# A change to a kernel

A Trainium2 kernel in Tile for eight cores. Each change is traced through the code before it is run; then its result is given, and at the end why.

## The reference

~~~python
import numpy as np
import jax
import jax.numpy as jnp
def _softmax(x, axis=-1):
    return jax.nn.softmax(x, axis=axis)
def _gelu(x):
    return jax.nn.gelu(x, approximate=True)
def _silu(x):
    return jax.nn.silu(x)
def _sigmoid(x):
    return jax.nn.sigmoid(x)
def _layernorm(x, axis=-1, eps=1e-05):
    m = jnp.mean(x, axis=axis, keepdims=True)
    v = jnp.var(x, axis=axis, keepdims=True)
    return (x - m) / jnp.sqrt(v + eps)
def _scatter_add(tgt, idx, src, axis=0):
    return tgt.at[idx].add(src)
def _segment_sum(src, seg, n):
    return jax.ops.segment_sum(src, seg, n)
kernel_name = 'mk_prb_d1_jaxref_r4_a5c8c1'
def setup_float32(seed: int=0):
    np.random.seed(seed)
    _w = jnp.asarray
    def _L0_attn_setup():
        import jax, jax.numpy as jnp
        import numpy as np
        import math
        NUM_HEADS = 8
        EMB = 256
        HEAD_DIM = 128
        B, T = (1, 1024)
        def sinusoidal_pe(T, d, dtype=jnp.float32):
            pos = jnp.arange(T, dtype=dtype)[:, None]
            inv_freq = jnp.exp(-math.log(10000.0) * jnp.arange(0, d, 2, dtype=dtype) / d)
            ang = pos * inv_freq[None, :]
            pe = jnp.zeros((T, d), dtype=dtype)
            pe = pe.at[:, 0::2].set(jnp.sin(ang))
            pe = pe.at[:, 1::2].set(jnp.cos(ang))
            return pe
        key = jax.random.key(0)
        ks = jax.random.split(key, 6)
        s = lambda fan_in: 1.0 / math.sqrt(fan_in)
        x = jax.random.normal(ks[0], (B, T, EMB), dtype=jnp.float32)
        Wq = jax.random.normal(ks[1], (EMB, NUM_HEADS * HEAD_DIM), dtype=jnp.float32) * s(EMB)
        bq = jax.random.normal(ks[2], (NUM_HEADS * HEAD_DIM,), dtype=jnp.float32) * s(EMB)
        Wkv = jax.random.normal(ks[3], (EMB, 2 * HEAD_DIM), dtype=jnp.float32) * s(EMB)
        bkv = jax.random.normal(ks[4], (2 * HEAD_DIM,), dtype=jnp.float32) * s(EMB)
        Wo = jax.random.normal(ks[5], (NUM_HEADS * HEAD_DIM, EMB), dtype=jnp.float32) * s(NUM_HEADS * HEAD_DIM)
        return {'x': x, 'Wq': Wq, 'bq': bq, 'Wkv': Wkv, 'bkv': bkv, 'Wo': Wo}
    _L0_attn_in = _L0_attn_setup()
    def _L0_ffn_setup():
        import jax, jax.numpy as jnp
        import numpy as np
        DIM = 256
        def _reference_tuple_inner(x, W_r, W_k, W_v, mu_r, mu_k):
            B, T, C = x.shape
            x_prev = jnp.concatenate([jnp.zeros((B, 1, C), x.dtype), x[:, :-1, :]], axis=1)
            xr = mu_r * x + (1.0 - mu_r) * x_prev
            xk = mu_k * x + (1.0 - mu_k) * x_prev
            r = jax.nn.sigmoid(jnp.einsum('btc,dc->btd', xr, W_r))
            k = jnp.einsum('btc,dc->btd', xk, W_k)
            k_act = jnp.square(jax.nn.relu(k))
            out = r * jnp.einsum('btc,dc->btd', k_act, W_v)
            new_state = x[:, -1, :]
            return (out, new_state)
        key = jax.random.key(0)
        ks = jax.random.split(key, 6)
        B, T, C = (8, 512, DIM)
        x = jax.random.normal(ks[0], (B, T, C), dtype=jnp.float32)
        s = 1.0 / np.sqrt(C)
        W_r = jax.random.uniform(ks[1], (C, C), jnp.float32, -s, s)
        W_k = jax.random.uniform(ks[2], (C, C), jnp.float32, -s, s)
        W_v = jax.random.uniform(ks[3], (C, C), jnp.float32, -s, s)
        mu_r = jax.random.uniform(ks[4], (C,), jnp.float32)
        mu_k = jax.random.uniform(ks[5], (C,), jnp.float32)
        return {'x': x, 'W_r': W_r, 'W_k': W_k, 'W_v': W_v, 'mu_r': mu_r, 'mu_k': mu_k}
    _L0_ffn_in = _L0_ffn_setup()
    _d = {'L0_attn_x': _L0_attn_in['x'], 'L0_attn_Wq': _L0_attn_in['Wq'], 'L0_attn_bq': _L0_attn_in['bq'], 'L0_attn_Wkv': _L0_attn_in['Wkv'], 'L0_attn_bkv': _L0_attn_in['bkv'], 'L0_attn_Wo': _L0_attn_in['Wo'], 'L0_ffn_W_r': _L0_ffn_in['W_r'], 'L0_ffn_W_k': _L0_ffn_in['W_k'], 'L0_ffn_W_v': _L0_ffn_in['W_v'], 'L0_ffn_mu_r': _L0_ffn_in['mu_r'], 'L0_ffn_mu_k': _L0_ffn_in['mu_k']}
    _x0 = _d['L0_attn_x']
    _d['L0_attn_x'] = jax.random.normal(jax.random.fold_in(jax.random.key(0), 1), (8, 1024, 256), dtype=_x0.dtype)
    del _x0
    return _d
def reference_float32(L0_attn_x, L0_attn_Wq, L0_attn_bq, L0_attn_Wkv, L0_attn_bkv, L0_attn_Wo, L0_ffn_W_r, L0_ffn_W_k, L0_ffn_W_v, L0_ffn_mu_r, L0_ffn_mu_k):
    def _L0_attn_ref(x, Wq, bq, Wkv, bkv, Wo):
        import jax, jax.numpy as jnp
        import numpy as np
        import math
        NUM_HEADS = 8
        EMB = 256
        HEAD_DIM = 128
        B, T = (1, 1024)
        def sinusoidal_pe(T, d, dtype=jnp.float32):
            pos = jnp.arange(T, dtype=dtype)[:, None]
            inv_freq = jnp.exp(-math.log(10000.0) * jnp.arange(0, d, 2, dtype=dtype) / d)
            ang = pos * inv_freq[None, :]
            pe = jnp.zeros((T, d), dtype=dtype)
            pe = pe.at[:, 0::2].set(jnp.sin(ang))
            pe = pe.at[:, 1::2].set(jnp.cos(ang))
            return pe
        Bsz, Tlen, E = x.shape
        q = (x @ Wq + bq).reshape(Bsz, Tlen, NUM_HEADS, HEAD_DIM)
        kv = x @ Wkv + bkv
        k, v = (kv[..., :HEAD_DIM], kv[..., HEAD_DIM:])
        q = jnp.transpose(q, (0, 2, 1, 3))
        pe = sinusoidal_pe(Tlen, HEAD_DIM, x.dtype)
        q = q + pe[None, None, :, :]
        k = k + pe[None, :, :]
        scale = 1.0 / math.sqrt(HEAD_DIM)
        scores = jnp.einsum('bhqd,bkd->bhqk', q, k) * scale
        causal = jnp.tril(jnp.ones((Tlen, Tlen), dtype=bool))
        scores = jnp.where(causal[None, None, :, :], scores, jnp.finfo(scores.dtype).min)
        probs = jax.nn.softmax(scores, axis=-1)
        attn = jnp.einsum('bhqk,bkd->bhqd', probs, v)
        out = jnp.transpose(attn, (0, 2, 1, 3)).reshape(Bsz, Tlen, NUM_HEADS * HEAD_DIM)
        return out @ Wo
    def _L0_ffn_ref(x, W_r, W_k, W_v, mu_r, mu_k):
        import jax, jax.numpy as jnp
        import numpy as np
        DIM = 256
        def _reference_tuple_inner(x, W_r, W_k, W_v, mu_r, mu_k):
            B, T, C = x.shape
            x_prev = jnp.concatenate([jnp.zeros((B, 1, C), x.dtype), x[:, :-1, :]], axis=1)
            xr = mu_r * x + (1.0 - mu_r) * x_prev
            xk = mu_k * x + (1.0 - mu_k) * x_prev
            r = jax.nn.sigmoid(jnp.einsum('btc,dc->btd', xr, W_r))
            k = jnp.einsum('btc,dc->btd', xk, W_k)
            k_act = jnp.square(jax.nn.relu(k))
            out = r * jnp.einsum('btc,dc->btd', k_act, W_v)
            new_state = x[:, -1, :]
            return (out, new_state)
        return _reference_tuple_inner(x, W_r, W_k, W_v, mu_r, mu_k)[0]
    x = L0_attn_x
    xn = _layernorm(x, axis=-1)
    x = x + _L0_attn_ref(xn, L0_attn_Wq, L0_attn_bq, L0_attn_Wkv, L0_attn_bkv, L0_attn_Wo) + _L0_ffn_ref(xn, L0_ffn_W_r, L0_ffn_W_k, L0_ffn_W_v, L0_ffn_mu_r, L0_ffn_mu_k)
    return x
_drawn_inputs = setup_float32
def setup_float32(seed=0):
    import zlib
    import numpy as np
    out = dict(_drawn_inputs(seed))
    spreads = {}
    factors = {'L0_attn_bq': 4.922, 'L0_ffn_W_r': 3.247, 'L0_ffn_mu_r': 6.534}
    for name, (base, spread) in spreads.items():
        noise = np.random.default_rng([zlib.crc32(name.encode()), seed]).standard_normal(out[name].shape)
        drawn = base * np.exp(spread * noise) if base else spread * noise
        out[name] = jnp.asarray(drawn.astype(out[name].dtype))
    for name, factor in factors.items():
        out[name] = (out[name] * factor).astype(out[name].dtype)
    return out
def setup_inputs():
    return {k: jnp.asarray(v).astype(jnp.bfloat16) for k, v in setup_float32(0).items()}
def reference(**inputs):
    out = reference_float32(**{k: v.astype(jnp.float32) for k, v in inputs.items()})
    return jax.tree.map(lambda v: v.astype(jnp.bfloat16), out)
~~~

## The kernel

This version passes the check below. Lines that stand in the diff are not repeated here, as marked.

~~~python
import math
import numpy as np
import concourse.bass as bass
import concourse.tile as tile
from concourse import mybir
from concourse.kernels.custom_comms.operand import get_peer_info
from concourse.kernels.custom_comms.mesh import tile_mesh_allgather_device
from concourse.libnrt import ArmIdentity
BF16 = mybir.dt.bfloat16
I32 = mybir.dt.int32
F32 = mybir.dt.float32
ACTF = mybir.ActivationFunctionType
ALU = mybir.AluOpType
PE, ACT, DVE, POOL, SP = (
    mybir.EngineType.PE,
    mybir.EngineType.Activation,
    mybir.EngineType.DVE,
    mybir.EngineType.Pool,
    mybir.EngineType.SP,
)
T, E, H, D = 1024, 256, 8, 128
NT = T // 128
SCALE = 1.0 / math.sqrt(D)
# ... lines 24 to 30 stand in the diff
    pos = np.arange(T, dtype=np.float32)[:, None]
    inv = np.exp(-math.log(10000.0) * np.arange(0, D, 2, dtype=np.float32) / D).astype(np.float32)
    ang = pos * inv[None, :]
    pe = np.zeros((T, D), np.float32)
    pe[:, 0::2] = np.sin(ang)
    pe[:, 1::2] = np.cos(ang)
    return np.ascontiguousarray(pe.T)
def _core_table():
    arms = [ArmIdentity(k, n=512) for k in range(512)]
    return {(a.pa.node_id, a.logical % 128): a.pa for a in arms}
def kernel(tc: tile.TileContext, ins: dict, outs: list) -> None:
    import ml_dtypes
    nc = tc.nc
    out = outs[0]
    x = ins["L0_attn_x"][0]
    cores = _core_table()
    pe_np = _pe_table().astype(ml_dtypes.bfloat16)
    pe_dram = nc.inline_tensor(pe_np, name="pe_table")
    from contextlib import ExitStack
# ... lines 50 to 89 stand in the diff
        nc.vector.memset(vaug[:, :, D : D + 1], 1.0)
# ... lines 91 to 101 stand in the diff
        mv = cst.tile([128, NT, 2], F32, name="mv")
        rstd = cst.tile([128, NT], F32, name="rstd")
        kT = cst.tile([128, T], BF16, name="kT")
# ... lines 105 to 139 stand in the diff
                for c in range(2):
                    nc.tensor.matmul(
                        pv[:, i, :], xT[:, c, 1 + t * 128 : 1 + (t + 1) * 128], wkv[:, c, D : 2 * D],
                        start=c == 0, stop=c == 1,
                    )
            nc.vector.tensor_tensor(
                vaug[:, hf * 4 : hf * 4 + 4, 0:D], pv[:], bv[:].unsqueeze(1).to_broadcast([128, 4, D]), ALU.add
            )
        def q_half(hf, h):
            cs = slice(hf * 512, (hf + 1) * 512)
            pq = ps_m.tile([128, 512], F32, name="m")
            for c in range(2):
                nc.tensor.matmul(
# ... lines 153 to 159 stand in the diff
                for c in range(2):
                    nc.tensor.transpose(
                        pt[:, c, do * 128 : (do + 1) * 128], wffn[:, i, do, c * 128 : (c + 1) * 128], ident[:]
                    )
            if i == 2:
# ... lines 165 to 171 stand in the diff
            nc.gpsimd.tensor_tensor(d[:], xT[:, :, 1 + a : 513 + a], xT[:, :, a : 512 + a], ALU.subtract)
            res = []
            for i in range(2):
# ... lines 175 to 269 stand in the diff
            ne = wrk.tile([128, NT * H], BF16, name="ne", bufs=1)
            nc.vector.tensor_tensor(ne[:], recs[:], cl[:], ALU.not_equal)
            pc = ps_m.tile([128, NT * H], F32, name="m")
            nc.tensor.matmul(pc[:], ones[:], ne[:], start=True, stop=True)
            with nc.allow_low_precision("row counts are small integers"):
                nc.vector.tensor_reduce(out=flag[:], in_=pc[:], axis=mybir.AxisListType.X, op=ALU.max)
            cc.remote_dma_broadcast_einops(
                flags[:], flag[:], remote_sem=cc.sems[len(SENDS)], repeat="R p f -> S p R f"
            )
        def safe_path():
            mask = cst.tile([128, 1920], F32, name="sf_mask")
            nc.gpsimd.memset(mask[:], 0.0)
            nc.gpsimd.affine_select(
                out=mask[:], in_=mask[:], pattern=[[-1, 1920]], compare_op=ALU.is_ge,
                fill=-1e30, base=896, channel_multiplier=1,
            )
            mine_all = cst.tile([128, NT * E], BF16, name="sf_mine")
            every = cst.tile([128, 8, NT * E], BF16, name="sf_every")
            with tc.For_i(0, NT, 1) as qi:
                with tc.For_i(0, H, 1) as hi:
                    sc = cst.tile([128, T], F32, name="sf_sc")
                    for c in range(2):
                        ps = ps_m.tile([128, 512], F32, name="m")
                        nc.tensor.matmul(
                            ps[:], qT[:, bass.ds(hi, 1), bass.ds(qi * 128, 128)].rearrange("p a b -> p (a b)"),
                            kT[:, c * 512 : (c + 1) * 512], start=True, stop=True,
                        )
                        nc.vector.tensor_tensor(
                            sc[:, c * 512 : (c + 1) * 512], ps[:],
                            mask[:, bass.ds(896 + c * 512 - qi * 128, 512)], ALU.add,
                        )
                    mx = cst.tile([128, 1], F32, name="sf_mx")
                    nc.vector.tensor_reduce(out=mx[:], in_=sc[:], axis=mybir.AxisListType.X, op=ALU.max)
                    nc.vector.tensor_scalar(mx[:], mx[:], -SCALE, None, ALU.mult)
                    pr = cst.tile([128, T], BF16, name="sf_p")
                    den = cst.tile([128, 1], F32, name="sf_den")
                    nc.scalar.activation(pr[:], sc[:], ACTF.Exp, bias=mx[:], scale=SCALE, accum_out=den[:])
                    nc.vector.reciprocal(den[:], den[:])
                    tp = ps_m.tile([128, NT, 128], BF16, name="m")
                    for j in range(NT):
                        nc.tensor.transpose(tp[:, j, :], pr[:, j * 128 : (j + 1) * 128], ident[:])
                    pT = cst.tile([128, NT, 128], BF16, name="sf_pT")
                    nc.vector.tensor_copy(pT[:], tp[:])
                    o = ps_m.tile([128, D], F32, name="m")
                    for j in range(NT):
                        nc.tensor.matmul(o[:], pT[:, j, :], vaug[:, j, 0:D], start=j == 0, stop=j == NT - 1)
                    on = cst.tile([128, D], BF16, name="sf_on")
                    nc.vector.tensor_scalar(on[:], o[:], den[:], None, ALU.mult)
                    to = ps_m.tile([128, 128], BF16, name="m")
                    nc.tensor.transpose(to[:], on[:], ident[:])
                    oT = cst.tile([128, 128], BF16, name="sf_oT")
                    nc.vector.tensor_copy(oT[:], to[:])
                    po = ps_m.tile([128, E], F32, name="m")
                    nc.tensor.matmul(
                        po[:], oT[:], wo[:, bass.ds(hi, 1), :].rearrange("p a b -> p (a b)"), start=True, stop=True
                    )
                    yq = y[:, bass.ds(qi, 1), :].rearrange("p a b -> p (a b)")
                    nc.vector.tensor_tensor(yq, yq, po[:], ALU.add)
            nc.vector.tensor_copy(mine_all[:], y[:].rearrange("p a b -> p (a b)"))
            tile_mesh_allgather_device(
                tc, every[:], mine_all[:], "R p f -> S p R f", replica_groups=[list(range(8))]
            )
            for t in range(NT):
                nc.sync.dma_start(
                    out=out.rearrange("b (t p) e -> p b t e", p=128)[:, :, t, :],
                    in_=every[:, :, t * E : (t + 1) * E],
                )
        with tc.collective(
# ... lines 338 to 344 stand in the diff
                    me = cores[(arm.pa.node_id, arm.logical % 128)]
                    if rank == 0:
                        total = 0
                        for r in range(1, 8):
                            src = cores[(arm.pa.node_id, base + r)]
# ... lines 350 to 357 stand in the diff
                            recv[i][:, rank, :], mine[i][:], remote_sem=cc.sems[i],
                            pid=info.peer_pid, routing_id=info.peer_routing_id,
# ... lines 360 to 410 stand in the diff
            nc.vector.tensor_reduce(out=any_bad[:], in_=flags[:, :, 0], axis=mybir.AxisListType.X, op=ALU.max)
        bad = nc.values_load(any_bad[0:1, 0:1])
        with tc.If(bad > 0, preferred_fallthrough_block=False):
            safe_path()
~~~

## The check

Each version is built for the chip and then run in the instruction-level simulator with its race detector on. The run must end, and the outputs must be finite and agree with the reference within bounds. A version can fail by a data race, a semaphore race, a deadlock, NaN or inf, wrong values, a read of memory that it has not written, or a refusal by the build. The simulator fills memory that was never written with NaN and refuses most reads of bytes that still belong to an earlier tile. Tile gives a tile its slot at its first write; tiles of one tag take their slots in the order in which the code first writes them, while other ready work may be reordered; a deadlock over slots is found when the kernel is built. The race detector takes semaphore waits and drains, with what follows from them, as order. Queue order serves between TensorE's matmuls and transposes, except in the row-tile case below; on another engine it does not order a compute instruction's write after an earlier compute instruction's read, whatever the distance. It also counts as data races, when nothing orders them, two engines on one PSUM bank and 32-partition quadrant, reads included; two matmuls from different row tiles of one tiling mode into one bank and quadrant; and two Pool instructions in which different Q7 cores both read or both write the same 16 partitions, the cores being counted from each operand's start partition. A wait on an engine's compute instruction covers its earlier compute instructions. Most reads of SBUF or PSUM bytes last written under another tensor's name are refused, padding included.

## Change 1, to the kernel above

~~~diff
--- before.py
+++ after.py
@@ -24,7 +24,8 @@
 EPS = 1e-5
 HGROUPS = [(0, 3), (3, 3), (6, 2)]
 REC_LO, REC_HI = 1e-25, 1e25
-SENDS = [(0, 2), (2, 2), (4, 2), (6, 1), (7, 1)]
+ORDER = [1, 2, 3, 4, 5, 6, 7, 0]
+SENDS = [(1, 2), (3, 2), (5, 2), (7, 1), (0, 1)]
 def input_shard_spec():
     return {"L0_attn_x": (("core_a", "core_b", "hbm"), None, None)}
 def _pe_table():
@@ -50,40 +51,44 @@
     with ExitStack() as es:
         cst = es.enter_context(tc.sbuf_pool(name="cst", bufs=1))
         wrk = es.enter_context(tc.sbuf_pool(name="wrk", bufs=2))
-        pts = es.enter_context(tc.sbuf_pool(name="pts", bufs=6))
+        pts = es.enter_context(tc.sbuf_pool(name="pts", bufs=8))
         ps_s = es.enter_context(tc.psum_pool(name="ps_s", bufs=2))
         ps_o = es.enter_context(tc.psum_pool(name="ps_o", bufs=2))
         ps_m = es.enter_context(tc.psum_pool(name="ps_m", bufs=2))
         x_sb = cst.tile([128, NT, E], BF16, name="x_sb")
         xr_ = x.rearrange("(t p) e -> p t e", p=128)
-        nc.sync.dma_start(out=x_sb[:, 0:4, :], in_=xr_[:, 0:4, :])
         wkv = cst.tile([128, 2, 256], BF16, name="wkv")
-        nc.scalar.dma_start(out=wkv[:], in_=ins["L0_attn_Wkv"].rearrange("(c p) n -> p c n", p=128))
         wq = cst.tile([128, 2, H * D], BF16, name="wq")
-        nc.scalar.dma_start(out=wq[:], in_=ins["L0_attn_Wq"].rearrange("(c p) n -> p c n", p=128))
         pe = cst.tile([128, T], BF16, name="pe")
+        rows = cst.tile([16, 128], BF16, name="rows")
+        bv = cst.tile([128, D], BF16, name="bv")
+        wffn = cst.tile([128, 3, 2, 256], BF16, name="wffn")
+        wo = cst.tile([128, H, E], BF16, name="wo")
+        nc.sync.dma_start(out=x_sb[:, 0:2, :], in_=xr_[:, 0:2, :])
+        nc.scalar.dma_start(out=x_sb[:, 2:4, :], in_=xr_[:, 2:4, :])
+        nc.sync.dma_start(out=wkv[:], in_=ins["L0_attn_Wkv"].rearrange("(c p) n -> p c n", p=128))
+        nc.scalar.dma_start(out=rows[0:8, :], in_=ins["L0_attn_bq"].rearrange("(h d) -> h d", d=D))
         nc.sync.dma_start(out=pe[:], in_=pe_dram[:, :])
+        nc.scalar.dma_start(out=rows[8:10, :], in_=ins["L0_attn_bkv"].rearrange("(c d) -> c d", d=D))
+        nc.sync.dma_start(out=wq[:], in_=ins["L0_attn_Wq"].rearrange("(c p) n -> p c n", p=128))
+        nc.scalar.dma_start(out=rows[10:12, :], in_=ins["L0_ffn_mu_r"].rearrange("(c d) -> c d", d=128))
         nc.sync.dma_start(out=x_sb[:, 4:8, :], in_=xr_[:, 4:8, :])
-        bq = cst.tile([128, H], BF16, name="bq")
-        nc.gpsimd.dma_start(out=bq[:], in_=ins["L0_attn_bq"].rearrange("(h d) -> d h", d=D))
-        bkv = cst.tile([128, 2], BF16, name="bkv")
-        nc.gpsimd.dma_start(out=bkv[:], in_=ins["L0_attn_bkv"].rearrange("(c d) -> d c", d=D))
-        bv = cst.tile([128, D], BF16, name="bv")
-        nc.gpsimd.dma_start(out=bv[:], in_=ins["L0_attn_bkv"][D : 2 * D].partition_broadcast(128))
-        mu = cst.tile([128, 2, 2], BF16, name="mu")
-        nc.gpsimd.dma_start(out=mu[:, 0, :], in_=ins["L0_ffn_mu_r"].rearrange("(c d) -> d c", d=128))
-        nc.gpsimd.dma_start(out=mu[:, 1, :], in_=ins["L0_ffn_mu_k"].rearrange("(c d) -> d c", d=128))
-        wffn = cst.tile([128, 3, 2, 256], BF16, name="wffn")
+        nc.scalar.dma_start(out=rows[12:14, :], in_=ins["L0_ffn_mu_k"].rearrange("(c d) -> c d", d=128))
         for i, nme in enumerate(("L0_ffn_W_r", "L0_ffn_W_k", "L0_ffn_W_v")):
             nc.sync.dma_start(out=wffn[:, i], in_=ins[nme].rearrange("(c p) n -> p c n", p=128))
-        wo = cst.tile([128, H, E], BF16, name="wo")
         nc.sync.dma_start(out=wo[:], in_=ins["L0_attn_Wo"].rearrange("(h d) e -> d h e", d=D))
+        ones = cst.tile([128, 128], BF16, name="ones")
+        nc.vector.memset(ones[:], 1.0)
+        mhalf = cst.tile([128, 2], F32, name="mhalf")
+        nc.gpsimd.memset(mhalf[:], -0.5)
+        warm = cst.tile([128, 512], BF16, name="warm")
+        nc.vector.memset(warm[:], 0.0)
         ident = cst.tile([128, 128], BF16, name="ident")
-        nc.gpsimd.memset(ident[:], 1.0)
         nc.gpsimd.affine_select(
-            out=ident[:], in_=ident[:], pattern=[[-1, 128]], compare_op=ALU.is_equal,
+            out=ident[:], in_=ones[:], pattern=[[-1, 128]], compare_op=ALU.is_equal,
             fill=0.0, base=0, channel_multiplier=1,
         )
+        nc.gpsimd.dma_start(out=bv[:], in_=ins["L0_attn_bkv"][D : 2 * D].partition_broadcast(128))
         xT = cst.tile([128, 2, T + 2], BF16, name="xT")
         nc.vector.memset(xT[:, :, 0:1], 0.0)
         vaug = cst.tile([128, NT, D + 1], BF16, name="vaug")
@@ -91,11 +96,9 @@
         recv = []
         for i, (q0, n) in enumerate(SENDS):
             r = cst.tile([128, 8, n * E], BF16, name=f"recv{i}")
-            nc.gpsimd.memset(r[:].bitcast(F32), 0.0)
+            (nc.vector if i < 2 else nc.gpsimd).memset(r[:].bitcast(F32), 0.0)
             recv.append(r)
         recs = cst.tile([128, NT * H], F32, name="recs")
-        ones = cst.tile([128, 128], BF16, name="ones")
-        nc.vector.memset(ones[:], 1.0)
         flag = cst.tile([128, 1], I32, name="flag")
         flags = cst.tile([128, 8, 1], I32, name="flags")
         mine = [cst.tile([128, n * E], BF16, name=f"mine{i}") for i, (q0, n) in enumerate(SENDS)]
@@ -105,35 +108,48 @@
         qT = cst.tile([128, H, T], BF16, name="qT")
         y = cst.tile([128, NT, E], F32, name="y")
         wT = cst.tile([128, 3, 2, 256], BF16, name="wT")
-        def ln_half(hf):
-            t0 = hf * 4
-            for t in range(t0, t0 + 4):
+        cols = cst.tile([128, 16], F32, name="cols")
+        def warm_up(n):
+            pw = ps_m.tile([128, 512], F32, name="m")
+            for _ in range(n):
+                nc.tensor.matmul(pw[:], warm[:, 0:128], warm[:], start=True, stop=True)
+        def ln_stats(t0):
+            for t in (t0, t0 + 1):
                 st = wrk.tile([128, 6], F32, name="st", bufs=4)
                 nc.vector.bn_stats(out=st[:], in_=x_sb[:, t, :])
                 nc.vector.bn_aggr(out=mv[:, t, :], in_=st[:])
-            lv = wrk.tile([128, 4], F32, name="lv")
-            nc.vector.tensor_scalar(lv[:], mv[:, t0 : t0 + 4, 1], EPS, None, ALU.add)
-            nc.scalar.activation(lv[:], lv[:], ACTF.Ln)
-            nc.scalar.activation(rstd[:, t0 : t0 + 4], lv[:], ACTF.Exp, scale=-0.5)
-            pt = ps_m.tile([128, 2, 512], BF16, name="m")
-            for t in range(t0, t0 + 4):
-                xn = wrk.tile([128, E], BF16, name="xn", bufs=4)
+            ve = wrk.tile([128, 2], F32, name="ve")
+            nc.gpsimd.tensor_scalar(ve[:], mv[:, t0 : t0 + 2, 1], EPS, None, ALU.add)
+            nc.gpsimd.tensor_tensor(rstd[:, t0 : t0 + 2], ve[:], mhalf[:], ALU.pow)
+            res = []
+            for t in (t0, t0 + 1):
+                xn = wrk.tile([128, E], BF16, name="xn", bufs=8)
                 nc.vector.tensor_scalar(
                     xn[:], x_sb[:, t, :], mv[:, t, 0:1], rstd[:, t : t + 1], ALU.subtract, ALU.mult
                 )
+                res.append(xn)
+            return res
+        def ln_transpose(t0, xns):
+            pt = ps_m.tile([128, 2, 256], BF16, name="m")
+            for i, xn in enumerate(xns):
                 for c in range(2):
                     nc.tensor.transpose(
-                        pt[:, c, (t - t0) * 128 : (t - t0 + 1) * 128], xn[:, c * 128 : (c + 1) * 128], ident[:]
-                    )
-            nc.scalar.copy(out=xT[:, :, 1 + hf * 512 : 1 + (hf + 1) * 512], in_=pt[:])
-        def kv_half(hf):
+                        pt[:, c, i * 128 : (i + 1) * 128], xn[:, c * 128 : (c + 1) * 128], ident[:]
+                    )
+            nc.scalar.copy(out=xT[:, :, 1 + t0 * 128 : 1 + (t0 + 2) * 128], in_=pt[:])
+        def bias_cols():
+            pt = ps_m.tile([128, 16], BF16, name="m")
+            nc.tensor.transpose(pt[:, 0:14], rows[0:14, :], ident[0:14, 0:14])
+            nc.scalar.copy(out=cols[:, 0:14], in_=pt[:, 0:14])
+        def k_half(hf):
             cs = slice(hf * 512, (hf + 1) * 512)
             pk = ps_m.tile([128, 512], F32, name="m")
             for c in range(2):
                 nc.tensor.matmul(
                     pk[:], wkv[:, c, 0:D], xT[:, c, 1 + hf * 512 : 1 + (hf + 1) * 512], start=c == 0, stop=c == 1
                 )
-            nc.vector.scalar_tensor_tensor(kT[:, cs], pk[:], bkv[:, 0:1], pe[:, cs], ALU.add, ALU.add)
+            nc.vector.scalar_tensor_tensor(kT[:, cs], pk[:], cols[:, 8:9], pe[:, cs], ALU.add, ALU.add)
+        def v_half(hf):
             pv = ps_m.tile([128, 4, D], F32, name="m")
             for i in range(4):
                 t = hf * 4 + i
@@ -153,7 +169,7 @@
                     pq[:], wq[:, c, h * D : (h + 1) * D], xT[:, c, 1 + hf * 512 : 1 + (hf + 1) * 512],
                     start=c == 0, stop=c == 1,
                 )
-            nc.vector.scalar_tensor_tensor(qT[:, h, cs], pq[:], bq[:, h : h + 1], pe[:, cs], ALU.add, ALU.add)
+            nc.vector.scalar_tensor_tensor(qT[:, h, cs], pq[:], cols[:, h : h + 1], pe[:, cs], ALU.add, ALU.add)
         def w_transpose(i):
             pt = ps_m.tile([128, 2, 256], BF16, name="m")
             for do in range(2):
@@ -165,7 +181,7 @@
                 nc.scalar.mul(out=wT[:, i], in_=pt[:], mul=0.5)
             else:
                 nc.scalar.copy(out=wT[:, i], in_=pt[:])
-        mixes = {}
+        mixes, kacts, tanhs = {}, {}, {}
         def mix(hf):
             a = hf * 512
             d = wrk.tile([128, 2, 512], BF16, name="dx")
@@ -175,95 +191,47 @@
                 m = wrk.tile([128, 2, 512], BF16, name=f"mix{i}")
                 for c in range(2):
                     nc.vector.scalar_tensor_tensor(
-                        m[:, c, :], d[:, c, :], mu[:, i, c : c + 1], xT[:, c, a : 512 + a], ALU.mult, ALU.add
+                        m[:, c, :], d[:, c, :], cols[:, 10 + 2 * i + c : 11 + 2 * i + c],
+                        xT[:, c, a : 512 + a], ALU.mult, ALU.add,
                     )
                 res.append(m)
             mixes[hf] = res
-        def ffn_half(hf):
-            xr, xk = mixes[hf]
-            ka = wrk.tile([128, 2, 512], BF16, name="ka")
-            for dc in range(2):
-                pk = ps_m.tile([128, 512], F32, name="m")
+            kacts[hf] = wrk.tile([128, 2, 512], BF16, name="ka")
+        def ffn_k(hf, dc):
+            xk, ka = mixes[hf][1], kacts[hf]
+            pk = ps_m.tile([128, 512], F32, name="m")
+            for c in range(2):
+                nc.tensor.matmul(
+                    pk[:], wT[:, 1, c, dc * 128 : (dc + 1) * 128], xk[:, c, :], start=c == 0, stop=c == 1
+                )
+            rk = wrk.tile([128, 512], BF16, name="rk")
+            nc.scalar.activation(rk[:], pk[:], ACTF.Relu)
+            nc.gpsimd.tensor_tensor(ka[:, dc, :], rk[:], rk[:], ALU.mult)
+        def ffn_r(hf, tp):
+            xr = mixes[hf][0]
+            pr = ps_m.tile([128, 2, E], F32, name="m")
+            for i in range(2):
+                tt = tp * 2 + i
                 for c in range(2):
                     nc.tensor.matmul(
-                        pk[:], wT[:, 1, c, dc * 128 : (dc + 1) * 128], xk[:, c, :], start=c == 0, stop=c == 1
-                    )
-                rk = wrk.tile([128, 512], BF16, name="rk")
-                nc.scalar.activation(rk[:], pk[:], ACTF.Relu)
-                nc.gpsimd.tensor_tensor(ka[:, dc, :], rk[:], rk[:], ALU.mult)
-            for tp in range(2):
-                pr = ps_m.tile([128, 2, E], F32, name="m")
-                for i in range(2):
-                    tt = tp * 2 + i
-                    for c in range(2):
-                        nc.tensor.matmul(
-                            pr[:, i, :], xr[:, c, tt * 128 : (tt + 1) * 128], wT[:, 0, c, :], start=c == 0, stop=c == 1
-                        )
-                th = wrk.tile([128, 2, E], BF16, name="th")
-                nc.scalar.activation(th[:], pr[:], ACTF.Tanh, scale=0.5)
-                pv = ps_m.tile([128, 2, E], F32, name="m")
-                for i in range(2):
-                    tt = tp * 2 + i
-                    for c in range(2):
-                        nc.tensor.matmul(
-                            pv[:, i, :], ka[:, c, tt * 128 : (tt + 1) * 128], wT[:, 2, c, :], start=c == 0, stop=c == 1
-                        )
-                tg = hf * 4 + tp * 2
-                nc.vector.scalar_tensor_tensor(y[:, tg : tg + 2, :], th[:], 1.0, pv[:], ALU.add, ALU.mult)
-                nc.gpsimd.tensor_tensor(y[:, tg : tg + 2, :], y[:, tg : tg + 2, :], x_sb[:, tg : tg + 2, :], ALU.add)
+                        pr[:, i, :], xr[:, c, tt * 128 : (tt + 1) * 128], wT[:, 0, c, :], start=c == 0, stop=c == 1
+                    )
+            th = wrk.tile([128, 2, E], BF16, name="th", bufs=4)
+            nc.scalar.activation(th[:], pr[:], ACTF.Tanh, scale=0.5)
+            tanhs[hf, tp] = th
+        def ffn_v(hf, tp):
+            ka, th = kacts[hf], tanhs[hf, tp]
+            pv = ps_m.tile([128, 2, E], F32, name="m")
+            for i in range(2):
+                tt = tp * 2 + i
+                for c in range(2):
+                    nc.tensor.matmul(
+                        pv[:, i, :], ka[:, c, tt * 128 : (tt + 1) * 128], wT[:, 2, c, :], start=c == 0, stop=c == 1
+                    )
+            tg = hf * 4 + tp * 2
+            nc.vector.scalar_tensor_tensor(y[:, tg : tg + 2, :], th[:], 1.0, pv[:], ALU.add, ALU.mult)
+            nc.gpsimd.tensor_tensor(y[:, tg : tg + 2, :], y[:, tg : tg + 2, :], x_sb[:, tg : tg + 2, :], ALU.add)
         zero_reg = nc.gpsimd.to_reg(0.0)
-        ots = {}
-        def attn(qt):
-            OT = wrk.tile([128, H, 128], BF16, name="OT", bufs=3)
-            nj = qt + 1
-            for h0, nh in HGROUPS:
-                o = ps_o.tile([128, 3, D + 1], F32, name="o")
-                first = True
-                for j0 in range(0, nj, 2):
-                    jn = min(2, nj - j0)
-                    s = ps_s.tile([128, 2, 512], F32, name="s")
-                    for jj in range(jn):
-                        j = j0 + jj
-                        nc.tensor.matmul(
-                            s[:, jj, 0 : nh * 128], kT[:, j * 128 : (j + 1) * 128],
-                            qT[:, h0 : h0 + nh, qt * 128 : (qt + 1) * 128], start=True, stop=True,
-                        )
-                    p = pts.tile([128, 2, 3 * 128], BF16, name="p")
-                    nc.scalar.activation(p[:, 0:jn, 0 : nh * 128], s[:, 0:jn, 0 : nh * 128], ACTF.Exp, scale=SCALE)
-                    if j0 + jn == nj:
-                        dg = p[:, jn - 1, 0 : nh * 128]
-                        nc.gpsimd.affine_select(
-                            out=dg, in_=dg, pattern=[[0, nh], [1, 128]], compare_op=ALU.is_ge,
-                            fill=zero_reg, base=0, channel_multiplier=-1,
-                        )
-                    for jj in range(jn):
-                        j = j0 + jj
-                        for hh in range(nh):
-                            nc.tensor.matmul(
-                                o[:, hh, :], p[:, jj, hh * 128 : (hh + 1) * 128], vaug[:, j, :],
-                                start=first, stop=j == nj - 1, skip_group_check=True,
-                            )
-                            first = False
-                rec = recs[:, qt * H + h0 : qt * H + h0 + nh]
-                nc.vector.reciprocal(rec, o[:, 0:nh, D])
-                on = wrk.tile([128, 3, D], BF16, name="on", bufs=3)
-                nc.vector.tensor_tensor(
-                    on[:, 0:nh, :], o[:, 0:nh, 0:D], rec.unsqueeze(2).to_broadcast([128, nh, D]), ALU.mult
-                )
-                pt = ps_m.tile([128, 3, 128], BF16, name="m")
-                for hh in range(nh):
-                    nc.tensor.transpose(pt[:, hh, :], on[:, hh, :], ident[:])
-                nc.vector.tensor_copy(OT[:, h0 : h0 + nh, :], pt[:, 0:nh, :])
-            ots[qt] = OT
-        def fin(qt):
-            OT = ots[qt]
-            po = ps_m.tile([128, E], F32, name="m")
-            for h in range(H):
-                nc.tensor.matmul(po[:], OT[:, h, :], wo[:, h, :], start=h == 0, stop=h == H - 1)
-            for i, (q0, n) in enumerate(SENDS):
-                if q0 <= qt < q0 + n:
-                    k = qt - q0
-                    nc.vector.tensor_tensor(mine[i][:, k * E : (k + 1) * E], po[:], y[:, qt, :], ALU.add)
         def check_rows():
             cl = wrk.tile([128, NT * H], F32, name="cl", bufs=1)
             nc.vector.tensor_scalar(cl[:], recs[:], REC_LO, REC_HI, ALU.max, ALU.min)
@@ -338,7 +306,8 @@
             replica_groups=[list(range(8))], shared_outs=[r[:] for r in recv] + [flags[:]], sems=len(SENDS) + 1
         ) as cc:
             def send(i):
-                q0, n = SENDS[i]
+                if i < len(SENDS):
+                    q0, n = SENDS[i]
                 for arm in tc.SwitchCoreId([POOL]):
                     rank = arm.logical % 8
                     base = arm.logical % 128 - rank
@@ -350,8 +319,9 @@
                             total += bin(get_peer_info(src, me).peer_dma_mask).count("1")
                         if i == 0:
                             cc.wait_entry_barrier(synchronizes=[])
-                        cc.wait_inc(cc.sems[i], total, acquire=[recv[i][:]])
-                    else:
+                        else:
+                            cc.wait_inc(cc.sems[i - 1], total, acquire=[recv[i - 1][:]])
+                    elif i < len(SENDS):
                         tgt = cores[(arm.pa.node_id, base)]
                         info = get_peer_info(me, tgt)
                         cc.remote_dma(
@@ -360,51 +330,178 @@
                             dma_engine_mask=info.peer_dma_mask,
                         )
                 ov = out.rearrange("b (t p) e -> p b t e", p=128)
-                nc.sync.dma_start(
-                    out=ov[:, 0, q0 : q0 + n, :], in_=mine[i][:].rearrange("p (t e) -> p t e", t=n)
-                )
-                for t in range(n):
+                if i < len(SENDS):
                     nc.sync.dma_start(
-                        out=ov[:, 1:8, q0 + t, :], in_=recv[i][:, 1:8, t * E : (t + 1) * E]
-                    )
-            ln_half(0)
-            kv_half(0)
-            for h in range(H):
-                q_half(0, h)
-            ln_half(1)
-            attn(0)
-            kv_half(1)
+                        out=ov[:, 0, q0 : q0 + n, :], in_=mine[i][:].rearrange("p (t e) -> p t e", t=n)
+                    )
+                if i > 0:
+                    q0, n = SENDS[i - 1]
+                    for t in range(n):
+                        nc.sync.dma_start(
+                            out=ov[:, 1:8, q0 + t, :], in_=recv[i - 1][:, 1:8, t * E : (t + 1) * E]
+                        )
+            fill = []
+            done = set()
+            def run(key):
+                if key in done:
+                    return 0
+                done.add(key)
+                for dep in tasks[key][2]:
+                    run(dep)
+                tasks[key][0]()
+                return tasks[key][1]
+            tasks = {}
+            def task(key, cost, fn, deps=()):
+                tasks[key] = (fn, cost, list(deps))
+            xns = {}
+            for hf in range(2):
+                x01, x23 = hf * 4, hf * 4 + 2
+                for t0 in (x01, x23):
+                    task(("x", t0), 512, lambda t0=t0: (xns.__setitem__(t0, ln_stats(t0)), ln_transpose(t0, xns[t0])))
+                task(("k", hf), 1024, lambda hf=hf: k_half(hf), [("x", x01), ("x", x23)])
+                task(("v", hf), 1024, lambda hf=hf: v_half(hf), [("x", x01), ("x", x23)])
+                for h in range(H):
+                    task(("q", hf, h), 1024, lambda hf=hf, h=h: q_half(hf, h), [("x", x01), ("x", x23)])
+                task(("mix", hf), 0, lambda hf=hf: mix(hf), [("x", x01), ("x", x23)])
+                for dc in range(2):
+                    task(("fk", hf, dc), 1024, lambda hf=hf, dc=dc: ffn_k(hf, dc), [("w", 1), ("mix", hf)])
+                for tp in range(2):
+                    task(("fr", hf, tp), 1024, lambda hf=hf, tp=tp: ffn_r(hf, tp), [("w", 0), ("mix", hf)])
+                    task(
+                        ("fv", hf, tp), 1024, lambda hf=hf, tp=tp: ffn_v(hf, tp),
+                        [("w", 2), ("fk", hf, 0), ("fk", hf, 1), ("fr", hf, tp)],
+                    )
             for i in range(3):
-                w_transpose(i)
-            mix(0)
-            attn(1)
-            ffn_half(0)
-            fin(0)
-            fin(1)
-            send(0)
-            attn(2)
-            for h in range(4):
-                q_half(1, h)
-            fin(2)
-            attn(3)
-            for h in range(4, 8):
-                q_half(1, h)
-            fin(3)
-            send(1)
-            mix(1)
-            attn(4)
-            ffn_half(1)
-            fin(4)
-            attn(5)
-            fin(5)
-            send(2)
-            attn(6)
-            fin(6)
-            send(3)
-            attn(7)
+                task(("w", i), 512, lambda i=i: w_transpose(i))
+            task("cols", 16, bias_cols)
+            ffn = lambda hf: [("fk", hf, 0), ("fk", hf, 1), ("fr", hf, 0), ("fr", hf, 1), ("fv", hf, 0), ("fv", hf, 1)]
+            plan = {
+                1: [("q", 0, h) for h in range(3, 8)] + [("x", 4), ("x", 6)],
+                2: [("k", 1), ("v", 1), ("w", 1), ("w", 0), ("w", 2), ("mix", 0)] + [("q", 1, h) for h in range(0, 2)],
+                3: ffn(0) + [("q", 1, h) for h in range(2, 8)],
+                4: [("mix", 1)],
+                5: ffn(1)[:3],
+                6: ffn(1)[3:],
+                7: [],
+                0: [],
+            }
+            S_units, PV_units = [], []
+            for qt in ORDER:
+                nj = qt + 1
+                js = [list(range(j, min(j + 2, nj))) for j in range(0, nj, 2)]
+                for g in range(len(HGROUPS)):
+                    us = [(qt, g, tuple(j)) for j in js]
+                    S_units += [us[-1]] + us[:-1]
+                    PV_units += us
+            ptile, otile, ots, onts, pos = {}, {}, {}, {}, [0]
+            post = []
+            def emit_s(u):
+                qt, g, js = u
+                h0, nh = HGROUPS[g]
+                hf = qt // 4
+                for h in range(h0, h0 + nh):
+                    pos[0] += run(("q", hf, h))
+                for j in js:
+                    pos[0] += run(("k", j // 4))
+                s = ps_s.tile([128, 2, 512], F32, name="s")
+                p = pts.tile([128, 2, 3 * 128], BF16, name="p")
+                n, jn = nh * 128, len(js)
+                for jj, j in enumerate(js):
+                    nc.tensor.matmul(
+                        s[:, jj, 0:n], kT[:, j * 128 : (j + 1) * 128],
+                        qT[:, h0 : h0 + nh, qt * 128 : (qt + 1) * 128], start=True, stop=True,
+                    )
+                nc.scalar.activation(p[:, 0:jn, 0:n], s[:, 0:jn, 0:n], ACTF.Exp, scale=SCALE)
+                if js[-1] == qt:
+                    dg = p[:, jn - 1, 0:n]
+                    nc.gpsimd.affine_select(
+                        out=dg, in_=dg, pattern=[[0, nh], [1, 128]], compare_op=ALU.is_ge,
+                        fill=zero_reg, base=0, channel_multiplier=-1,
+                    )
+                ptile[u] = p
+                pos[0] += jn * n
+            def emit_pv(u):
+                qt, g, js = u
+                h0, nh = HGROUPS[g]
+                for j in js:
+                    pos[0] += run(("v", j // 4))
+                if js[0] == 0:
+                    otile[qt, g] = ps_o.tile([128, 3, D + 1], F32, name="o")
+                o, p = otile[qt, g], ptile.pop(u)
+                for jj, j in enumerate(js):
+                    for hh in range(nh):
+                        nc.tensor.matmul(
+                            o[:, hh, :], p[:, jj, hh * 128 : (hh + 1) * 128], vaug[:, j, :],
+                            start=j == 0 and hh == 0, stop=j == qt, skip_group_check=True,
+                        )
+                pos[0] += len(js) * nh * 129
+                if js[-1] == qt:
+                    rec = recs[:, qt * H + h0 : qt * H + h0 + nh]
+                    nc.vector.reciprocal(rec, o[:, 0:nh, D])
+                    on = wrk.tile([128, 3, D], BF16, name="on", bufs=3)
+                    nc.vector.tensor_tensor(
+                        on[:, 0:nh, :], o[:, 0:nh, 0:D], rec.unsqueeze(2).to_broadcast([128, nh, D]), ALU.mult
+                    )
+                    onts[qt, g] = on
+                    post.append((pos[0] + 1800, lambda: transpose_o(qt, g)))
+            def transpose_o(qt, g):
+                h0, nh = HGROUPS[g]
+                if g == 0:
+                    ots[qt] = wrk.tile([128, H, 128], BF16, name="OT", bufs=3)
+                OT, on = ots[qt], onts.pop((qt, g))
+                pt = ps_m.tile([128, 3, 128], BF16, name="m")
+                for hh in range(nh):
+                    nc.tensor.transpose(pt[:, hh, :], on[:, hh, :], ident[:])
+                nc.vector.tensor_copy(OT[:, h0 : h0 + nh, :], pt[:, 0:nh, :])
+                pos[0] += nh * 128
+                if g == len(HGROUPS) - 1:
+                    post.append((pos[0] + 1000, lambda: fin(qt)))
+            def fin(qt):
+                OT = ots[qt]
+                po = ps_m.tile([128, E], F32, name="m")
+                for h in range(H):
+                    nc.tensor.matmul(po[:], OT[:, h, :], wo[:, h, :], start=h == 0, stop=h == H - 1)
+                pos[0] += H * E
+                run(("fv", qt // 4, 0)), run(("fv", qt // 4, 1))
+                for i, (q0, n) in enumerate(SENDS):
+                    if q0 <= qt < q0 + n:
+                        k = qt - q0
+                        nc.vector.tensor_tensor(mine[i][:, k * E : (k + 1) * E], po[:], y[:, qt, :], ALU.add)
+                        sent[i] = sent.get(i, 0) + 1
+                        if sent[i] == n:
+                            send(i)
+            sent = {}
+            def drain_post(force=False):
+                while post and (force or post[0][0] <= pos[0]):
+                    post.pop(0)[1]()
+            with tc.manual_schedule(engines={PE}):
+                warm_up(8)
+                run(("x", 0))
+                run(("x", 2))
+                run("cols")
+                run(("k", 0))
+                run(("v", 0))
+                for h in range(3):
+                    run(("q", 0, h))
+                LA = 3
+                si = 0
+                seg_units = {qt: [u for u in PV_units if u[0] == qt] for qt in ORDER}
+                for qt in ORDER:
+                    items = list(plan[qt])
+                    us = seg_units[qt]
+                    for n, u in enumerate(us):
+                        k = PV_units.index(u)
+                        while si < min(len(S_units), k + LA + 1):
+                            emit_s(S_units[si])
+                            si += 1
+                        drain_post()
+                        want = (len(plan[qt]) * (n + 1) + len(us) - 1) // len(us)
+                        while len(plan[qt]) - len(items) < want:
+                            pos[0] += run(items.pop(0))
+                        emit_pv(u)
+                drain_post(True)
             check_rows()
-            fin(7)
-            send(4)
+            send(len(SENDS))
             cc.wait_inc(cc.sems[len(SENDS)], 16, acquire=[flags[:]])
         any_bad = cst.tile([128, 1], I32, name="any_bad")
         with nc.allow_low_precision("integer maximum of row counts"):
~~~

### Trace

1. Hunks in order.
   - `ORDER`/`SENDS`: rows 1..7, then 0.
   - Loads: `pts` 6→8, DMAs spread over sync and scalar, new `rows`, `warm`, `mhalf`, `ones` moved earlier, `ident` selected from `ones`, `recv[0..1]` memset on VectorE.
   - LayerNorm: two-tile pieces, Pool `pow`, `xn` bufs 8, `cols` from a transpose of `rows`.
   - FFN: split into `ffn_k`, `ffn_r`, `ffn_v`, with `th` bufs 4.
   - `send`: the receive wait moves one call later.
   - Driver: tasks, S/PV units and delayed `post` work under `manual_schedule(engines={PE})`.

2. Are the bias columns right? `rows` gets 0:8 bq, 8:10 bkv, 10:12 mu_r and 12:14 mu_k. The transpose reads exactly `rows[0:14, :]`, so rows 14 and 15 are never read. It writes 14 two-byte elements per partition, an even unit-step run; the Trainium skill's PSUM page says pairs then land at their own addresses. `cols[:, 8:9]` is the K bias and `cols[:, 10 + 2 * i + c : ...]` gives mu_r at 10, 11 and mu_k at 12, 13. `run("cols")` precedes `run(("k", 0))`. Indices agree.

3. LayerNorm: `ve` = var + eps, then `pow` with -0.5, both operands F32 [128,2] in SBUF, which Pool may reach. The value equals the old exp(-0.5 ln). Whether Pool's `tensor_tensor` accepts `pow` the Trainium skill does not say; nothing printed refuses it. Pieces write `xT` 1..256, 257..512, 513..768, 769..1024. `mix(0)` reads 0..512, column 0 coming from the memset; `mix(1)` reads 512..1024. All are written first.

4. PSUM: `ps_s` 4096 B × 2 is 4 banks, `ps_o` 1548 B rounds to 1 bank × 2, `ps_m` at most 2048 B × 2. Total 8 banks, full but fitting. `pw` is written by eight start/stop matmuls on one queue and never read.

5. SBUF: the large fixed tiles are recv 32768, every 32768, qT 16384, y 8192, mask 7680, and about 50 KB of others, near 148 KB. `wrk` is about 35 KB and `pts` 12 KB. Near 196 KB against about 208 KiB, so there is clear room.

6. Do S and PV orders agree? For qt=7 a group's S order is u3,u0,u1,u2 and its PV order u0..u3. Before PV k, S has reached k+3, so every popped `ptile` exists: u2, S index 3, is issued before PV 0. Live p tiles are at most 4 at a PV; S index 8 is emitted before PV 5, while the early diagonal tile of index 0 goes at PV 3. Eight slots suffice even in rotation.

7. Accumulation: `start=j == 0 and hh == 0` clears the bank's bits; hh=1,2 at j=0 find clear bits and overwrite. PV units ascend in j, and each `o` has its own bank. For qt=0 the single unit has j=0 with start and stop. Sound.

8. Could `on` (bufs=3) deadlock with PE fixed in order? First trips: S 0..3 bring pos to 768+3072+768+2048+512+384 = 7552; PV(1,0) gives 8326, due 10126. The next trip adds 768 and 774: 9868. Third: +384 = 10252, and (1,0) is transposed. A lag of about two groups fits three slots.
   At the end: after the last PV of 7, all S is issued. Take that as p0; (7,2) is due p0+1800, while qt=0 adds only 387+387+258 = 1032. Up to four `on` tiles then want three slots: (7,2), (0,0), (0,1), (0,2). `on(0,2)` waits for the transpose of (7,2), which comes in `drain_post(True)` after PV(0,2). Does anything on PE before that need `on(0,2)`? PV(0,2) takes the `o` slot of (0,0), freed once `on(0,0)` is written, and that had a slot: (7,1) reached 2312 > 1800 before the third unit of its next group. So the transpose of (7,2) can run, and its OT copy is ready VectorE work that may go ahead of the waiting write. No cycle.

9. `fin` issues `po` and then `run(("fv", ...))` before `po` is evacuated. For fin(1) this may pull fk, fk, fr and fv, several "m" tiles, while `po` holds one slot. Slots come from a free pool, so the others cycle through the second: each is evacuated by ACT or VectorE without needing `po`. The `fv` evacuation needs `th` (4 tiles in all, 4 bufs) and writes `y`, which then releases `po`. The add reading `y[:, qt, :]` is written after `run`, so it sees finished rows. This is the tightest place, but it progresses.

10. OT has 3 bufs. Each fin is queued behind at most a few transposes; at the end OT(7) and OT(0) coexist. The closures `lambda: transpose_o(qt, g)` capture locals of one call, so no late binding; the task lambdas bind by defaults.

11. `send`: fins run 1,2 / 3,4 / 5,6 / 7 / 0, so calls are 0..4 in order, then `send(5)`. Rank 0: call 0 does the barrier; call i waits `cc.sems[i - 1]` for `total` and acquires `recv[i - 1]`. Peers send 0..4 in calls 0..4, and in call 5 their arm does nothing. Each semaphore still has one wait, with the same total. The DMAs of `recv[i - 1]` follow the acquire in the same call, using `q0, n = SENDS[i - 1]`. Rank 0's wait in call 1 needs only the peers' call 0, and no peer's later work waits on rank 0 beyond the barrier. `check_rows` now sits after `send(4)`; its broadcast precedes rank 0's last wait, which needs sends already issued. No mutual wait appears.

12. VectorE now zeroes `recv[0..1]`: is that ordered before remote writes? They are in `shared_outs`, and the memsets are traced before the collective. The entry machinery itself is not printed. Peers read zeros for `recv`, which is written memory.

13. Order of faults: none is certain. The riskiest access is `po` held across the FFN tasks, closed by free slot allocation together with `run(("fv", qt // 4, 0))` standing before the add. Remaining doubt is Pool `pow`, the empty arms, and switches inside the manual schedule. The forecast is a pass.

Verdict before the run: it passes the check (chance of passing: 73 in 100).

### Result

The version passed the check.

## Why change 1 passed

A near version gave wrong values:

~~~text
AssertionError: relative error 1.561954e-01 > 2e-2
assert 0.15619541168933465 < 0.02
~~~

From that version to this one:

~~~diff
--- before.py
+++ after.py
@@ -84,5 +84,4 @@
         warm = cst.tile([128, 512], BF16, name="warm")
         nc.vector.memset(warm[:], 0.0)
-        nc.vector.memset(rows[:], 0.0)
         ident = cst.tile([128, 128], BF16, name="ident")
         nc.gpsimd.affine_select(
@@ -141,6 +140,6 @@
         def bias_cols():
             pt = ps_m.tile([128, 16], BF16, name="m")
-            nc.tensor.transpose(pt[:], rows[:], ident[0:16, 0:16])
-            nc.scalar.copy(out=cols[:], in_=pt[:])
+            nc.tensor.transpose(pt[:, 0:14], rows[0:14, :], ident[0:14, 0:14])
+            nc.scalar.copy(out=cols[:, 0:14], in_=pt[:, 0:14])
         def k_half(hf):
             cs = slice(hf * 512, (hf + 1) * 512)
~~~

The place where a near version broke is `rows`. Four scalar-queue DMAs fill rows 0 to 13, which `bias_cols` turns into columns 0 to 13 of `cols`, among them every column that is read. Nothing later writes `rows`, and `nc.tensor.transpose(pt[:, 0:14], rows[0:14, :], ident[0:14, 0:14])` takes only the written rows, so rows 14 and 15 need no fill.

The near version had `nc.vector.memset(rows[:], 0.0)`, standing in the code after those loads. Tile's tracking keeps a later write to the same bytes behind the earlier ones, so the zeros replaced the loaded data. All 16 columns then came out 0: no query or key bias, and both mix weights 0, which leaves the mixes as the previous row alone. The value bias survived, since `bv` has its own DMA. That is finite and properly ordered, hence `relative error 1.561954e-01 > 2e-2` with no race reported. Under that tracking the later write in program order decides the value.

The 14-row form keeps it right without a fill. Dropping the memset alone, with a 16-row transpose, would read two rows that nothing wrote (not run).

On a chip. No chip run of this version is shown, and a pass in the simulator leaves that open.

The trace in hindsight. Step 2 decided the bias path: it checked the row map and that rows 14 and 15 are not read. It did not ask whether anything writes `rows` after the loads, the point on which the near version failed. Step 11 is false in "call i waits `cc.sems[i - 1]`" and "Rank 0's wait in call 1": `cc.wait_inc` there only declares the count, and later accesses to `recv[i - 1]` wait, so the output DMAs are held; its conclusion stands. Also false there is "no peer's later work waits on rank 0 beyond the barrier": every core's read of `flags` waits for 16 increments, 2 of them from rank 0's broadcast. That closes no cycle, since rank 0's broadcast needs no peer's flag. The recounted sums agree: 7552, 8326, 9868, 10252, 2312, 1032. The result settles the open doubts on Pool `pow`, the empty arms and the switches under `manual_schedule`, for the build and simulator. Step 3's `pow` was a guess; step 12 rested on unprinted entry machinery.

To carry over. When a change packs small loads into one partly filled tile, check that any memset of the tile stands before the loads in the code, or that there is none and the readers take only the loaded rows.
